# A change to a kernel

A Trainium2 kernel in raw Bass. Each change is traced through the code before it is run; then its result is given, and at the end why.

## The inputs

From the reference program:

~~~python
kernel_name = 'mk_seq_preln_d1_jaxref_r8_da3bb0'
~~~

The reference program's inputs, by name, type and shape:

~~~text
L0_attn_x: float32 [8, 512, 128]
L0_attn_Wq: float32 [128, 128]
L0_attn_bq: float32 [128]
L0_attn_Wk: float32 [128, 128]
L0_attn_bk: float32 [128]
L0_attn_Wv: float32 [128, 128]
L0_attn_bv: float32 [128]
L0_attn_Wo: float32 [128, 128]
L0_attn_bo: float32 [128]
L0_ffn_Wg_s: float32 [256, 128]
L0_ffn_Wu_s: float32 [256, 128]
L0_ffn_Wd_s: float32 [128, 256]
L0_ffn_Wg: float32 [8, 256, 128]
L0_ffn_Wu: float32 [8, 256, 128]
L0_ffn_Wd: float32 [8, 128, 256]
L0_ffn_Wr: float32 [8, 128]
L0_ffn_rb: float32 [8]
~~~

## The kernel

This version passes the check below. Parts that the changes do not touch are left out, as marked.

~~~python
from contextlib import ExitStack
import numpy as np
import concourse.bass as bass
from concourse import mybir
ALU = mybir.AluOpType
ACT = mybir.ActivationFunctionType
AX = mybir.AxisListType
F32 = mybir.dt.float32
F16 = mybir.dt.float16
U32 = mybir.dt.uint32
I32 = mybir.dt.int32
P = 128
ROWS, SEQ, DM = 8, 512, 128
HEADS, DK = 16, 8
GROUPS, PER = 4, 4
TT = SEQ // P
EXP, HID, CH = 9, 256, 2
ROUTED = EXP - 1
PAD = ROUTED + 6
EPS = 1e-5
GRID = 128.0
MAGIC_K, MAGIC_Q = 1.5 * 2.0 ** 15, 2.0 ** 15
KSCALE = 8.0
QSCALE = (GRID / KSCALE) * 30.0 / (np.sqrt(DK) * 2.0 * np.pi)
SIN_SCALE = -float(np.nextafter(np.float32(2.0 * np.pi / GRID), np.float32(0.0)))
PAIRS = HEADS // 2
SUM_ROW, BACK_ROW = 24, 25
def two_halves(hi, lo):
    bits = np.array([lo, hi], np.float16).view(np.float32)
    return float(bits[0])
TWO_MAGIC_Q = two_halves(MAGIC_Q, MAGIC_Q)
TWO_MAGIC_K = two_halves(MAGIC_K, MAGIC_K)
TWO_BACK_K = -two_halves(-MAGIC_K, -MAGIC_K)
XSCALE, WSCALE = 256.0, 64.0
HSCALE = 16.0
UNSCALE = 1.0 / (XSCALE * WSCALE)
DOWN_UNSCALE = 1.0 / (HSCALE * WSCALE)
WCOLS = 2 * HID + CH * DM
TO_WHOLE = 1.5 * 2.0 ** 23
SLOTS = 2 * GROUPS * TT
UNITS = SLOTS // 2
RING = 4
LAG = 4
LAST_SUMS = {0: 14, 2: 15}
TAIL = ROWS * SLOTS
TAIL_SUMS = {0: 14, 1: 15}
S_XT1, S_COPYX1, S_Q, S_SCALEQ, S_K, S_SCALEK, S_V = 1, 2, 3, 4, 8, 9, 11
S_QHI, S_QLO, S_KHI, S_PLACEV, S_KLO, S_KNEG = 5, 6, 10, 13, 16, 17
S_STOREQ, S_LOADQ, S_STOREK, S_LOADK = 7, 12, 18, 22
S_STATS1, S_AGGR1, S_POW1, S_APPLY1, S_ADDBO = 27, 28, 28, 29, 31
S_COPYO, S_OUT, S_RES, S_STATS2, S_AGGR2, S_POW2, S_APPLY2, S_XHI, S_XLO = 3, 6, 7, 8, 9, 9, 11, 14, 15
S_XT2, S_COPYX2, S_ROUTE, S_LOGIT, S_TANH, S_TOP, S_CHOOSE = 16, 17, 19, 20, 20, 21, 22
S_PREFIX, S_DISPATCH, S_SCATTER = 23, 24, 27
E_COPYO, E_OUT, E_RES, E_POW2, E_APPLY2, E_XS = 1, 3, 3, 4, 5, 5
E_XT2, E_COPYX2, E_ROUTE, E_LOGIT, E_TANH, E_TOP = 9, 9, 11, 11, 11, 12
E_TILES = 12
PLACE_AT = {1: 2, 3: 3, 9: 4, 11: 5, 17: 6, 19: 7}
FIRST_SHIFT = 2
PREP_FIRST, PREP_EVERY = 12, 4
ROUTE_GROUPS = [(0, 1), (2, 3), (4, 5), (6,)]
DENSE = 7
GROUP_OF = {j: g for g, rows in enumerate(ROUTE_GROUPS) for j in rows}
GTILES = [2 * TT * len(rows) + ROUTED - 1 for rows in ROUTE_GROUPS]
MAXT = max(GTILES)
MAXN = TT * max(len(rows) for rows in ROUTE_GROUPS)
XT, HR, HB, YR = 5, 5, 8, 6
BATCH = 6
BANKS = 3
def token_tile(g, j, t):
    return MAXN - TT * len(ROUTE_GROUPS[g]) + TT * ROUTE_GROUPS[g].index(j) + t
def scatter_slot(g, k):
    return SLOTS * (ROUTE_GROUPS[g][-1] + 1) + S_SCATTER + k
SCATTERS = [2 * TT * len(rows) for rows in ROUTE_GROUPS]
SHARED, SPARSE, FULL = "shared", "sparse", "full"
def plan():
    shared = [(SLOTS * (j + 1) + S_COPYX2 + 3, (SHARED, j, t, None)) for j in range(ROWS - 1) for t in range(TT)]
    sparse = [(scatter_slot(g, SCATTERS[g]) + 8, (SPARSE, g, i, None)) for g in range(len(ROUTE_GROUPS)) for i in range(GTILES[g])]
    tiles, slots = [], []
    for a in range(SLOTS + 1, TAIL, 2):
        urgent = shared and a >= SLOTS * (shared[0][1][1] + 2) + 24
        queue = shared if urgent else sparse if sparse and sparse[0][0] <= a else shared
        if queue and queue[0][0] <= a:
            tiles.append(queue.pop(0)[1])
            slots.append(a)
    late = [tile for _, tile in shared]
    dense = [(SHARED, DENSE, t, None) for t in range(TT)] + [(FULL, DENSE, t, e) for t in range(TT) for e in range(ROUTED)]
    a = TAIL
    while sparse or late or dense:
        ready = sparse and sparse[0][0] <= a
        other = not ready or (a - TAIL) % 3 == 0
        if late and other:
            tiles.append(late.pop(0))
            slots.append(a)
        elif a >= TAIL + E_TILES and dense and other:
            tiles.append(dense.pop(0))
            slots.append(a)
        elif ready:
            tiles.append(sparse.pop(0)[1])
            slots.append(a)
        a += 1
    return tiles, slots
TILES, GU_SLOT = plan()
NT = len(TILES)
def down_slots():
    out = []
    for a in GU_SLOT:
        a = a + 6
        out.append(max(a, out[-1]) if out else a)
    return out
D_SLOT = down_slots()
HID_SLOT = GU_SLOT
ROUTED_TILES = [i for i, tile in enumerate(TILES) if tile[0] == SPARSE]
RANK = {i: r for r, i in enumerate(ROUTED_TILES)}
D_MAIN = sum(a < TAIL + 2 for a in D_SLOT)
GU_MAIN = sum(a < TAIL + 2 for a in GU_SLOT)
LAST_TILE = {}
for _i, _tile in enumerate(TILES):
    LAST_TILE[_tile[:2]] = _i
END = D_SLOT[-1] + 1
def batches():
    return [(g, a, min(a + BATCH, GTILES[g])) for g in range(len(ROUTE_GROUPS)) for a in range(0, GTILES[g], BATCH)]
BATCHES = batches()
def row_slots():
    out = []
    for r, i in enumerate(ROUTED_TILES):
        g = TILES[i][1]
        a = scatter_slot(g, SCATTERS[g]) + 1
        if r >= XT:
            a = max(a, GU_SLOT[ROUTED_TILES[r - XT]] + 1)
        out.append(max(a, out[-1]) if out else a)
    return out
ROW_SLOT = row_slots()
Y_SLOT = [D_SLOT[i] + 1 for i in ROUTED_TILES]
LAST_RANK = [RANK[LAST_TILE[SPARSE, g]] for g in range(len(ROUTE_GROUPS))]
def gather_slots():
    taken = {scatter_slot(g, k) for g in range(len(ROUTE_GROUPS)) for k in range(SCATTERS[g])}
    out = []
    for g in range(len(ROUTE_GROUPS)):
        a, mine = Y_SLOT[LAST_RANK[g]] + 6, []
        while len(mine) < SCATTERS[g]:
            if a not in taken:
                mine.append(a)
                taken.add(a)
            a += 1
        out.append(mine)
    return out
GATHER_SLOT = gather_slots()
GATHERS_BEFORE = [sum(SCATTERS[:g]) for g in range(len(ROUTE_GROUPS))]
def combine_slot(g, row):
    last = GATHER_SLOT[g][2 * TT * (row + 1) - 1]
    return max(last + 3, D_SLOT[-1] + 1) if g == len(ROUTE_GROUPS) - 1 else last + 8
END = max(END, combine_slot(len(ROUTE_GROUPS) - 1, 0) + 3)
HI_ACT = [i for i, a in enumerate(HID_SLOT) if a >= TAIL + 2]
_gathering = {a for slots in GATHER_SLOT for a in slots}
LO_DVE = [i for i in HI_ACT if HID_SLOT[i] + 1 in _gathering or HID_SLOT[i] >= GATHER_SLOT[-1][0]]
HI_DVE = [i for i in range(NT) if i not in HI_ACT]
LO_POOL = [i for i in range(NT) if i not in LO_DVE]
LO_SLOT = [a + 1 if i in HI_ACT else a for i, a in enumerate(HID_SLOT)]
def at(slots):
    found = {}
    for i, a in enumerate(slots):
        found.setdefault(a, []).append(i)
    return found
GU_AT, D_AT, HID_AT, LO_AT = at(GU_SLOT), at(D_SLOT), at(HID_SLOT), at(LO_SLOT)
ROWS_AT, Y_AT = at(ROW_SLOT), at(Y_SLOT)
BATCH_AT = at([GU_SLOT[TILES.index((SPARSE, g, first, None))] - 1 for g, first, _ in BATCHES])
for _j in range(ROWS - 1):
    assert _j + 2 >= ROWS or GU_SLOT[LAST_TILE[SHARED, _j]] < SLOTS * (_j + 3) + S_XT2
def scatters_at(a):
    return [(g, k // (2 * TT), k // 2 % TT, k % 2) for g in range(len(ROUTE_GROUPS))
            for k in [a - scatter_slot(g, 0)] if 0 <= k < SCATTERS[g]]
def gathers_at(a):
    return [(g, k // (2 * TT), k // 2 % TT, k % 2) for g in range(len(ROUTE_GROUPS))
            for k, slot in enumerate(GATHER_SLOT[g]) if slot == a]
def combines_at(a):
    return [(g, row) for g, rows in enumerate(ROUTE_GROUPS) for row in range(len(rows)) if combine_slot(g, row) == a]
def combined_rows(g, row):
    return sum(len(rows) for rows in ROUTE_GROUPS[:g]) + row + 1
def prep_at(a):
    e, off = divmod(a - PREP_FIRST, PREP_EVERY)
    return e if 0 <= e < EXP and off == 0 else None
def sine_attention_moe_kernel(nc, x, wq, bq, wk, bk, wv, bv, wo, bo, wgu, wd, wr, rb, ident, out):
    with ExitStack() as ctx:
        def sb(name, shape, dt=F32):
            return ctx.enter_context(nc.sbuf_tensor(name, shape, dt))
        def ps(name, shape):
            return ctx.enter_context(nc.psum_tensor(name, shape, F32))
        def sem(name):
            return ctx.enter_context(nc.semaphore(name))
        def sems(name, n):
            return [sem(f"{name}{i}") for i in range(n)]
        def dram(name, shape, dt):
            return nc.dram_tensor(name, shape, dt, kind="Internal").ap()
        score = [ps(f"score{i}", [P, 2, SEQ]) for i in range(2)]
        o_ps, g_ps, d_ps, r_ps = (ps(n, [P, SEQ]) for n in ("o_ps", "g_ps", "d_ps", "r_ps"))
        g_banks = [g_ps[:, :], score[0][:, 0, :], score[0][:, 1, :]]
        d_banks = [d_ps[:, :], score[1][:, 0, :], score[1][:, 1, :]]
        x_all = sb("x_all", [P, ROWS * TT * DM])
        keys = [sb(f"keys{i}", [P, PAIRS, SEQ], F16) for i in range(2)]
# ... lines 200 to 231 left out
        y_sb = [sb(f"y_sb{i}", [P, DM]) for i in range(YR)]
        y_back = sb("y_back", [P, MAXN * 2, DM])
        stage = [y_back[:, :, :].rearrange("p t n -> p (t n)")[:, i * WCOLS:(i + 1) * WCOLS] for i in range(2)]
        zeros = sb("zeros", [P, 2 * DM], F16)
        logit, tanh_z = sb("logit", [P, TT, ROUTED]), sb("tanh_z", [P, TT, ROUTED])
# ... lines 237 to 239 left out
        weight = [sb(f"weight{i}", [P, MAXN, ROUTED]) for i in range(2)]
        place = [[sb(f"place{i}{c}", [P, MAXN], U32) for c in "ab"] for i in range(len(ROUTE_GROUPS))]
        share = [[sb(f"share{i}{c}", [P, MAXN]) for c in "ab"] for i in range(len(ROUTE_GROUPS))]
        expert = [sb(f"expert{i}", [P, MAXT], I32) for i in range(len(ROUTE_GROUPS))]
        spread, whole = sb("spread", [P, ROUTED]), sb("whole", [P, ROUTED])
        scan = [sb(f"scan{i}", [P, 2 * ROUTED]) for i in range(4)]
        before = sb("before", [P, ROUTED])
# ... lines 247 to 253 left out
        x_sorted = [dram(f"x_sorted{i}", (MAXT * P, 2 * DM), F16) for i in range(2)]
        y_sorted = [dram(f"y_sorted{i}", (MAXT * P, DM), F32) for i in range(2)]
        ld_x0, ld_x1, ld_x, ld_id, ld_qk, ld_wv, ld_small, ld_wo, ld_r = (
            sem(n) for n in ("ld_x0", "ld_x1", "ld_x", "ld_id", "ld_qk", "ld_wv", "ld_small", "ld_wo", "ld_r"))
        zeroed, lanes, consts, table_step = sem("zeroed"), sem("lanes"), sem("consts"), sem("table_step")
        magic_step, magic_rows, bias_ready = sem("magic_step"), sem("magic_rows"), sem("bias_ready")
        staged, w_hi_ready, w_split = sems("staged", 2), sem("w_hi_ready"), sem("w_split")
        stats_done, mv_done, var_ready, rstd_ready = (
            sems(n, 2) for n in ("stats_done", "mv_done", "var_ready", "rstd_ready"))
        xn_ready, xs_ready, x_hi_ready, pack_ready = (sem(n) for n in ("xn_ready", "xs_ready", "x_hi_ready", "pack_ready"))
        res_ready = sem("res_ready")
        xt1_done, xt_ready = sem("xt1_done"), sem("xt_ready")
        q_done, k_done, v_done = sem("q_done"), sem("k_done"), sem("v_done")
        qf_ready, kf_ready, v_ready = sem("qf_ready"), sem("kf_ready"), sem("v_ready")
        q_hi_ready, k_hi_ready = sem("q_hi_ready"), sem("k_hi_ready")
        q_split, k_split, k_negated = sem("q_split"), sem("k_split"), sem("k_negated")
        q_stored, k_stored = sem("q_stored"), sem("k_stored")
        puts_clear, puts_ready, put_done = sem("puts_clear"), sem("puts_ready"), sem("put_done")
        q_placed, k_placed, q_loaded, k_loaded = sem("q_placed"), sem("k_placed"), sem("q_loaded"), sem("k_loaded")
        scored, sined, summed = sem("scored"), sem("sined"), sem("summed")
        o_ready, y_done, x1_done = sem("o_ready"), sem("y_done"), sem("x1_done")
        xt2_done, x2t_ready = sem("xt2_done"), sem("x2t_ready")
        r_done, logit_ready, tanh_ready = sem("r_done"), sem("logit_ready"), sem("tanh_ready")
        top_step, mask_ready, weight_ready = sem("top_step"), sem("mask_ready"), sem("weight_ready")
        ranked, pos_ready, place_step, places_ready, experts_ready, shares_ready = (
            sem(n) for n in ("ranked", "pos_ready", "place_step", "places_ready", "experts_ready", "shares_ready"))
        cleared, scattered, gathered = sem("cleared"), sem("scattered"), sems("gathered", 2)
        xt_loaded, y_stored = sems("xt_loaded", XT), sems("y_stored", YR)
        gu_done, gate_ready, hid_ready, hi_by_dve, hi_by_act, lo_by_pool, lo_by_dve, down_done, d_read = (
            sem(n) for n in ("gu_done", "gate_ready", "hid_ready", "hi_by_dve", "hi_by_act", "lo_by_pool", "lo_by_dve", "down_done", "d_read"))
        half_summed, combined, out_stored = sem("half_summed"), sem("combined"), sem("out_stored")
        def x_row(b):
            return x_all[:, b * TT * DM:(b + 1) * TT * DM]
        def x_tile(b, t):
            return x_all[:, (b * TT + t) * DM:(b * TT + t + 1) * DM]
        block = ctx.enter_context(nc.Block())
        def gu_bank(i):
            return g_banks[i % BANKS] if i >= GU_MAIN else g_ps[:, :]
        def d_bank(i):
            return (d_banks[i % BANKS] if i >= D_MAIN else d_ps[:, :])[:, 0:DM]
        def weights_of(e, first, end):
            at = (ROUTED if e == 0 else e - 1) * 2 * WCOLS
            return w_all[:, at + first:at + end]
        def wait_hi(engine, i):
            if i in HI_ACT:
                engine.wait_ge(hi_by_act, HI_ACT.index(i) + 1)
            else:
                engine.wait_ge(hi_by_dve, HI_DVE.index(i) + 1)
        def wait_lo(engine, i):
            if i in LO_DVE:
                engine.wait_ge(lo_by_dve, LO_DVE.index(i) + 1)
            else:
                engine.wait_ge(lo_by_pool, LO_POOL.index(i) + 1)
        def scattered_by(g):
            return 16 * (GATHERS_BEFORE[g] + SCATTERS[g])
        @block.sync
        def _(sync):
            x_tiles = x.rearrange("b (t p) d -> p b t d", p=P)
            out_rows = out.rearrange("b (t p) d -> p b t d", p=P)
            def load_x(b, loaded):
                sync.dma_start(x_row(b).rearrange("p (t d) -> p t d", t=TT), x_tiles[:, b]).then_inc(loaded, 16)
            def store_k(n):
                sync.wait_ge(k_split, n + 1)
                sync.dma_start(k_three[:, 0:2], k_parts[:, :, :]).then_inc(k_stored, 16)
                sync.dma_start(k_three[:, 2:3], k_parts[:, 0:1, :]).then_inc(k_stored, 16)
                sync.wait_ge(k_negated, n)
                sync.dma_start(k_four[:, 0:2], k_minus[:, :, :]).then_inc(k_stored, 16)
                sync.dma_start(k_four[:, 2:4], k_minus[:, :, :]).then_inc(k_stored, 16)
            def store_q(n):
                sync.wait_ge(q_split, n + 1)
                hi, lo = (q_parts[:, i:i + 1, :] for i in range(2))
                sync.dma_start(q_four[:, 0:2], hi.broadcast_to([P, 2, SEQ])).then_inc(q_stored, 16)
                sync.dma_start(q_four[:, 2:4], lo.broadcast_to([P, 2, SEQ])).then_inc(q_stored, 16)
                sync.dma_start(q_three[:, 0:2], hi.broadcast_to([P, 2, SEQ])).then_inc(q_stored, 16)
                sync.dma_start(q_three[:, 2:3], lo).then_inc(q_stored, 16)
            def load_heads(tile, three, four, pairs, loaded):
                for i in range(2):
                    for row, n, store in ((0, 3, three), (32, 4, four)):
                        heads = store.rearrange("(j i d) g t -> i (d g) j t", j=PAIRS, i=2)
                        row += 64 * i
                        sync.dma_start(tile[row:row + DK * n, pairs, :], heads[i][:, pairs, :]).then_inc(loaded, 16)
            def load_queries(n):
                sync.wait_ge(q_stored, 64 * n)
                if n == 1:
                    sync.wait_ge(magic_rows, 2)
                load_heads(queries[n % 2], q_three, q_four, slice(0, PAIRS), q_loaded)
            def load_keys(n):
                sync.wait_ge(k_stored, 64 * n)
                load_heads(keys[n % 2], k_three, k_four, slice(0, PAIRS), k_loaded)
            def stage_weights(e):
                if e >= 2:
                    sync.wait_ge(w_split, e - 1)
                mine = stage[e % 2]
                sync.dma_start(mine[:, 0:2 * HID], wgu[e]).then_inc(staged[e % 2], 16)
                sync.dma_start(mine[:, 2 * HID:].rearrange("p (c n) -> p c n", c=CH),
                               wd[e].rearrange("(c p) n -> p c n", p=P)).then_inc(staged[e % 2], 16)
            def load_rows(r):
                _, g, tile, _ = TILES[ROUTED_TILES[r]]
                sync.wait_ge(scattered, scattered_by(g))
                if r >= XT:
                    sync.wait_ge(gu_done, ROUTED_TILES[r - XT] + 1)
                sync.dma_start_transpose(xt[r % XT][:, :, :], x_sorted[g % 2][tile * P:(tile + 1) * P, :]).then_inc(xt_loaded[r % XT], 16)
            def clear(i):
                sync.wait_ge(zeroed, 1)
                sync.dma_start(x_sorted[i].rearrange("(t p) n -> p t n", p=P),
                               zeros[:, :].unsqueeze(1).broadcast_to([P, MAXT, 2 * DM])).then_inc(cleared, 16)
            def store_y(r):
                i = ROUTED_TILES[r]
                _, g, tile, _ = TILES[i]
                if tile == 0 and g >= 2:
                    for row in range(len(ROUTE_GROUPS[g - 2])):
                        sync.wait_ge(gathered[row], 16 * 2 * TT * (g - 1))
                sync.wait_ge(d_read, i + 1)
                sync.dma_start(y_sorted[g % 2][tile * P:(tile + 1) * P, :], y_sb[r % YR][:, :]).then_inc(y_stored[r % YR], 16)
            def store_row(j, count):
                sync.wait_ge(combined, count)
                sync.dma_start(out_rows[:, j], x_row(j).rearrange("p (t d) -> p t d", t=TT)).then_inc(out_stored, 16)
            def store_last(t):
                sync.wait_ge(d_read, TILES.index((FULL, DENSE, t, ROUTED - 1)) + 1)
                sync.dma_start(out_rows[:, DENSE, t], x_tile(DENSE, t)).then_inc(out_stored, 16)
            load_x(0, ld_x0)
            sync.dma_start(wv_s[:, :], wv).then_inc(ld_wv, 16)
            sync.dma_start(bv_s[:, :], bv.partition_broadcast(P)).then_inc(ld_small, 16)
            sync.dma_start(bo_s[:, :], bo.partition_broadcast(P)).then_inc(ld_small, 16)
            sync.dma_start(rb_s[:, :], rb.partition_broadcast(P)).then_inc(ld_small, 16)
            sync.dma_start(wr_s[:, :], wr).then_inc(ld_r, 16)
            sync.dma_start(wo_s[:, :], wo).then_inc(ld_wo, 16)
            load_x(1, ld_x1)
            for a in range(END + 1):
                b, s = divmod(a, SLOTS)
                ahead = s - FIRST_SHIFT if b == 0 else s
                for r in ROWS_AT.get(a, ()):
                    load_rows(r)
                for r in Y_AT.get(a, ()):
                    store_y(r)
                if s == 2 and b + 2 < ROWS:
                    load_x(b + 2, ld_x)
                if a in (PREP_FIRST - 6, PREP_FIRST - 4):
                    stage_weights((a - PREP_FIRST + 6) // 2)
                if a in (SLOTS + 16, SLOTS + 18):
                    clear((a - SLOTS - 16) // 2)
                if b + 1 < ROWS:
                    if ahead == S_STOREQ:
                        store_q(b + 1)
                    if ahead == S_LOADQ:
                        load_queries(b + 1)
                    if ahead == S_STOREK:
                        store_k(b + 1)
                    if ahead == S_LOADK:
                        load_keys(b + 1)
                e = prep_at(a - 2)
                if e is not None and e + 2 < EXP:
                    stage_weights(e + 2)
                for g, row in combines_at(a - 2):
                    store_row(ROUTE_GROUPS[g][row], combined_rows(g, row))
                for t in range(TT):
                    if D_SLOT[TILES.index((FULL, DENSE, t, ROUTED - 1))] == a:
                        store_last(t)
            sync.wait_ge(out_stored, 16 * (ROWS - 1 + TT))
            sync.wait_ge(q_stored, 64 * (ROWS - 1))
            sync.wait_ge(k_stored, 64 * (ROWS - 1))
            for i in range(YR):
                sync.wait_ge(y_stored[i], 16 * len(range(i, len(ROUTED_TILES), YR)))
        @block.tensor
        def _(pe):
            def xt1(n):
                pe.wait_ge(xn_ready, 2 * n + 2)
                if n == 1 or n == 2:
                    pe.wait_ge(v_ready, n)
                    pe.wait_ge(q_placed, 1)
                if n >= 3:
                    pe.wait_ge(logit_ready, n - 2)
                    pe.wait_ge(pos_ready, sum(rows[-1] <= n - 3 for rows in ROUTE_GROUPS))
                for t in range(TT):
                    mm = pe.transpose(r_ps[:, t * P:(t + 1) * P], xn[:, t, :], id_s[:, :])
                mm.then_inc(xt1_done, 1)
            def project_q(n, bank):
                pe.wait_ge(xt_ready, n + 1)
                pe.matmul(bank, wq_s[:, :], xn_t[:, :], start=True, stop=True).then_inc(q_done, 1)
            def project_k(n, bank):
                if n:
                    pe.wait_ge(qf_ready, n + 1)
                if n >= 2:
                    pe.wait_ge(x1_done, n - 1)
                pe.matmul(bank, wk_s[:, :], xn_t[:, :], start=True, stop=True).then_inc(k_done, 1)
            def project_v(n, bank):
                if n:
                    pe.wait_ge(kf_ready, n + 1)
                for t in range(TT):
                    mm = pe.matmul(bank[:, t * P:(t + 1) * P], xn_t[:, t * P:(t + 1) * P], wv_s[:, :],
                                   start=True, stop=True)
                mm.then_inc(v_done, 1)
            def scores(b, u):
# ... lines 447 to 457 left out
                for i in range(2):
                    rows = slice(64 * i, 64 * i + 64)
                    mm = pe.matmul(score[h][:, i, :], keys[b % 2][rows, 2 * j + h, kt * P:(kt + 1) * P],
                                   queries[b % 2][rows, 2 * j + h, :], start=True, stop=True)
                mm.then_inc(scored, 1)
            def sum_values(b, k):
# ... lines 464 to 474 left out
            def project_out(j):
                pe.wait_ge(o_ready, j + 1)
                if j + 2 < ROWS:
                    pe.wait_ge(qf_ready, j + 3)
                else:
                    pe.wait_ge(logit_ready, j)
                    pe.wait_ge(pos_ready, sum(rows[-1] <= j - 1 for rows in ROUTE_GROUPS))
                for t in range(TT):
                    mm = pe.matmul(r_ps[:, t * P:(t + 1) * P], o_t[:, t * P:(t + 1) * P], wo_s[:, :],
                                   start=True, stop=True)
                mm.then_inc(y_done, 1)
# ... lines 486 to 497 left out
            def route(j):
                pe.wait_ge(x2t_ready, j + 1)
                x_t = x2_t[j % 2]
                for t in range(TT):
                    here = r_ps[:, t * ROUTED:(t + 1) * ROUTED]
                    hi, lo = (x_t[:, half * SEQ + t * P:half * SEQ + (t + 1) * P] for half in range(2))
                    pe.matmul(here, hi, wr_hi[:, :], start=True, stop=False)
                    pe.matmul(here, hi, wr_lo[:, :], start=False, stop=False)
                    pe.matmul(here, lo, wr_hi[:, :], start=False, stop=False)
                    mm = pe.matmul(here, lo, wr_lo[:, :], start=False, stop=True)
                mm.then_inc(r_done, 1)
# ... lines 509 to 523 left out
            def look_up(g, first, end):
                pe.wait_ge(experts_ready, g + 1)
                _, found = nc.values_load_multi_w_load_instructions(
                    expert[g][0:1, first:end], engines=[mybir.EngineType.PE], min_val=0, max_val=(ROUTED - 1) * 2 * WCOLS,
                    skip_runtime_bounds_check_because="tile_experts clamps the table")
                for k, value in enumerate(found):
                    place_of[g, first + k] = value
            def columns(i, first):
                kind, row, t, e = TILES[i]
                if kind == SPARSE:
                    return w_all[:, bass.ds(place_of[row, t] + first, P)]
                return weights_of(e + 1 if kind == FULL else 0, first, first + P)
# ... lines 536 to 572 left out
            def put_heads(bank, hi_place, lo_place, pair, halves):
                pe.matmul(bank, hi_place[:, pair, :], halves[:, 0, :], start=True, stop=False)
                pe.matmul(bank, lo_place[:, pair, :], halves[:, 1, :], start=False, stop=True).then_inc(put_done, 1)
            def put_keys(pair, bank):
                put_heads(bank, put_k_hi, put_k_lo, pair, first_k)
            def put_queries(pair, bank):
                put_heads(bank, put_q_hi, put_q_lo, pair, first_q)
# ... lines 580 to 594 left out
            pe.wait_ge(ld_wo, 16)
            for a in range(END + 1):
                b, s = divmod(a, SLOTS)
                tail = a - TAIL
# ... lines 599 to 644 left out
        def _(act):
            def copy_xt(n):
                act.wait_ge(xt1_done, n + 1)
                if n:
                    act.wait_ge(v_done, n)
                act.activation(xn_t[:, :], r_ps[:, :], ACT.Copy).then_inc(xt_ready, 1)
            def scale_q(n, bank):
                act.wait_ge(q_done, n + 1)
                if n:
                    act.wait_ge(q_split, n)
                act.activation(qf[:, :], bank, ACT.Identity, bias=bqs[:, 0:1], scale=float(QSCALE)).then_inc(qf_ready, 1)
            def scale_k(n, bank):
                act.wait_ge(k_done, n + 1)
                if n:
                    act.wait_ge(k_split, n)
                act.activation(kf[:, :], bank, ACT.Identity, bias=bks[:, 0:1], scale=KSCALE).then_inc(kf_ready, 1)
            def sine(b, u):
                k = u // 2
                act.wait_ge(scored, b * SLOTS + u + 1)
                if b or k >= RING:
                    act.wait_ge(summed, b * UNITS + k - RING + 1)
                act.activation(attn[k % RING][:, 2 * (u % 2):2 * (u % 2) + 2, :], score[u % 2][:, :, :], ACT.Sin,
                               scale=SIN_SCALE).then_inc(sined, 1)
            def copy_o(j):
                act.wait_ge(summed, j * UNITS + UNITS)
                if j:
                    act.wait_ge(y_done, j)
                act.activation(o_t[:, :], o_ps[:, :], ACT.Copy).then_inc(o_ready, 1)
            def copy_x2(j):
                act.wait_ge(xt2_done, j + 1)
                act.activation(x2_t[j % 2][:, :], r_ps[:, :].bitcast(F16), ACT.Copy).then_inc(x2t_ready, 1)
            def tanh_half(j):
                act.wait_ge(logit_ready, j + 1)
                act.activation(tanh_z[:, :, :], logit[:, :, :], ACT.Tanh, scale=0.5).then_inc(tanh_ready, 1)
            def silu(i):
                act.wait_ge(gu_done, i + 1)
                if i >= 2:
                    act.wait_ge(hid_ready, i - 1)
                act.activation(gate[i % 2][:, :], gu_bank(i)[:, 0:HID], ACT.Silu, scale=UNSCALE).then_inc(gate_ready, 1)
            def hidden_hi(i):
                act.wait_ge(hid_ready, i + 1)
                act.wait_ge(down_done, i - HB + 1)
                act.activation(hid_hi[i % HB][:, :], hid[i % HR][:, :], ACT.Copy).then_inc(hi_by_act, 1)
# ... lines 688 to 700 left out
            for pair, bank in enumerate((r_ps[:, :], score[1][:, 1, :])):
                act.wait_ge(put_done, 3 + pair)
                act.activation(queries[0][:, pair, :], bank, ACT.Identity, bias=q_rest[:, 0:1], scale=1.0).then_inc(q_placed, 1)
            for a in range(END + 1):
                b, s = divmod(a, SLOTS)
                tail = a - TAIL
# ... lines 707 to 735 left out
        def _(dve):
            def norm_stats(n, which):
                for t in range(TT):
                    ins = dve.bn_stats(stats[which][:, t, :], x_tile(n, t))
                ins.then_inc(stats_done[which], 1)
            def norm_aggr(n, which):
                dve.wait_ge(stats_done[which], n + 1)
                for t in range(TT):
                    ins = dve.bn_aggr(mv[which][:, t, :], stats[which][:, t, :])
                ins.then_inc(mv_done[which], 1)
                dve.wait_ge(mv_done[which], n + 1)
                if which == 0:
                    dve.tensor_scalar(var_eps[0][:, :], mv[0][:, :, 1], EPS, None, ALU.add).then_inc(var_ready[0], 1)
                else:
                    dve.tensor_scalar(var_eps[1][:, :], mv[1][:, :, 1], EPS, 1.0 / XSCALE ** 2, ALU.add, ALU.mult).then_inc(var_ready[1], 1)
            def norm_first(n, tiles):
                dve.wait_ge(rstd_ready[0], n + 1)
                if n:
                    dve.wait_ge(xt1_done, n)
                for t in tiles:
                    ins = dve.tensor_scalar(xn[:, t, :], x_tile(n, t), mv[0][:, t, 0:1], rstd[0][:, t:t + 1], ALU.subtract, ALU.mult)
                ins.then_inc(xn_ready, 1)
            def norm_second(n, tiles):
                dve.wait_ge(rstd_ready[1], n + 1)
                for t in tiles:
                    ins = dve.tensor_scalar(xs[:, t, :], x_tile(n, t), mv[1][:, t, 0:1], rstd[1][:, t:t + 1], ALU.subtract, ALU.mult)
                ins.then_inc(xs_ready, 1)
            def place_v(n, bank):
                dve.wait_ge(v_done, n + 1)
                for t in range(TT):
                    src = bank[:, t * P:(t + 1) * P].rearrange("p (a j d) -> p a j d", a=PER, j=GROUPS)
                    bias = bv_s[:, :].rearrange("p (a j d) -> p a j d", a=PER, j=GROUPS)
                    base = vals[n % 2][:, t, :]
                    dst = bass.AP(base.tensor, base.offset, [base.ap[0], [32, PER], [PER * 32 + DK, GROUPS], [1, DK]])
                    ins = dve.tensor_tensor(dst, src, bias, ALU.add)
                ins.then_inc(v_ready, 1)
            def q_hi(n):
                dve.wait_ge(qf_ready, n + 1)
                if n >= 2:
                    dve.wait_ge(q_stored, 64 * (n - 1))
                halves = q_parts if n else first_q
                dve.tensor_copy(halves[:, 0, :], qf[:, :]).then_inc(q_hi_ready, 1)
            def q_lo(n):
                dve.wait_ge(q_hi_ready, n + 1)
                halves = q_parts if n else first_q
                dve.tensor_tensor(halves[:, 1, :], qf[:, :], halves[:, 0, :], ALU.subtract).then_inc(q_split, 1)
            def k_hi(n):
                dve.wait_ge(kf_ready, n + 1)
                if n >= 2:
                    dve.wait_ge(k_stored, 64 * (n - 1))
                halves = k_parts if n else first_k
                dve.tensor_copy(halves[:, 0, :], kf[:, :]).then_inc(k_hi_ready, 1)
            def k_lo(n):
                dve.wait_ge(k_hi_ready, n + 1)
                halves = k_parts if n else first_k
                dve.tensor_tensor(halves[:, 1, :], kf[:, :], halves[:, 0, :], ALU.subtract).then_inc(k_split, 1)
            def k_neg(n):
                dve.wait_ge(k_split, n + 1)
                dve.tensor_scalar(k_minus[:, :, :], k_parts[:, :, :], -1.0, None, ALU.mult).then_inc(k_negated, 1)
            def put(matrix, first, step, n, skip, sign):
                flat = matrix.rearrange("p j m -> p (j m)")
                dst = bass.AP(flat.tensor, flat.offset + first, [flat.ap[0], [64, HEADS], [step, DK], [skip, n]])
                src = id_s[:, :].rearrange("p (h d) -> p h d", d=DK).unsqueeze(3).broadcast_to([P, HEADS, DK, n])
                return dve.tensor_scalar(dst, src, sign, None, ALU.mult)
            def place_keys(pair, bank):
                dve.wait_ge(put_done, 1 + pair if pair < 2 else 2 * pair + 1)
                dve.tensor_scalar(keys[0][:, pair, :], bank, k_rest[:, 0:1], None, ALU.add).then_inc(k_placed, 1)
            def place_queries(pair, bank):
                dve.wait_ge(put_done, 2 * pair + 2)
                dve.tensor_scalar(queries[0][:, pair, :], bank, q_rest[:, 0:1], None, ALU.add).then_inc(q_placed, 1)
            def magic_queries(par):
                dve.memset(queries[par][:, :, :].rearrange("p h t -> p (h t)").bitcast(F32), TWO_MAGIC_Q).then_inc(magic_rows, 1)
            def magic_keys(par):
                dve.tensor_copy(keys[par][:, :, :].rearrange("p h t -> p (h t)").bitcast(F32),
                                magic[:, 0:1].broadcast_to([P, PAIRS * SEQ // 2])).then_inc(magic_rows, 1)
            def split_weights(e):
                dve.wait_ge(w_hi_ready, e + 1)
                dve.scalar_tensor_tensor(out=weights_of(e, WCOLS, 2 * WCOLS), in0=stage[e % 2], scalar=WSCALE, in1=weights_of(e, 0, WCOLS),
                                         op0=ALU.mult, op1=ALU.subtract).then_inc(w_split, 1)
            def residual(j):
                dve.wait_ge(y_done, j + 1)
                dve.wait_ge(res_ready, j + 1)
                dve.tensor_tensor(x_row(j), r_ps[:, :], x_row(j), ALU.add).then_inc(x1_done, 1)
                dve.wait_ge(x1_done, j + 1)
            def pack_hi(j):
                dve.wait_ge(xs_ready, 2 * j + 2)
                if j == 0:
                    dve.wait_ge(consts, 3)
                if j >= 4:
                    dve.wait_ge(scattered, scattered_by(GROUP_OF[j - 4]))
                    dve.wait_ge(xt2_done, j - 3)
                dve.tensor_copy(x_pack[j % 4][:, :, 0:DM], xs[:, :, :]).then_inc(x_hi_ready, 1)
            def pack_lo(j):
                dve.wait_ge(x_hi_ready, j + 1)
                mine = x_pack[j % 4]
                dve.tensor_tensor(mine[:, :, DM:2 * DM], xs[:, :, :], mine[:, :, 0:DM], ALU.subtract).then_inc(pack_ready, 1)
            def logits(j):
                dve.wait_ge(r_done, j + 1)
                bias = rb_s[:, :].unsqueeze(1).broadcast_to([P, TT, ROUTED])
                dve.scalar_tensor_tensor(out=logit[:, :, :], in0=r_ps[:, 0:TT * ROUTED].rearrange("p (t e) -> p t e", t=TT),
                                         scalar=UNSCALE, in1=bias, op0=ALU.mult, op1=ALU.add).then_inc(logit_ready, 1)
            def top_two(j):
                step = 4 * j
                dve.wait_ge(tanh_ready, j + 1)
                dve.tensor_scalar(prob[:, :, 0:ROUTED], tanh_z[:, :, :], 0.5 * DOWN_UNSCALE, 0.5 * DOWN_UNSCALE, ALU.mult, ALU.add).then_inc(top_step, 1)
                dve.wait_ge(top_step, step + 1)
                for t in range(TT):
                    ins = dve.max(top8[:, t, :], prob[:, t, 0:ROUTED])
                ins.then_inc(top_step, 1)
                dve.wait_ge(top_step, step + 2)
                dve.tensor_copy(wanted[:, :, 0:2], top8[:, :, 0:2]).then_inc(top_step, 1)
            def choose(j):
                g = GROUP_OF.get(j, len(ROUTE_GROUPS))
                t0 = token_tile(g, j, 0) if j in GROUP_OF else 0
                step = 4 * j
# ... lines 851 to 855 left out
                if j in GROUP_OF:
                    dve.tensor_scalar(mask[g % 2][:, t0:t0 + TT, :], rest[:, :, 0:ROUTED], -1.5, None, ALU.is_lt).then_inc(mask_ready, 1)
                dve.scalar_tensor_tensor(out=weight[g % 2][:, t0:t0 + TT, :], in0=rest[:, :, 0:ROUTED], scalar=-1.5,
                                         in1=prob[:, :, 0:ROUTED], op0=ALU.is_lt, op1=ALU.mult).then_inc(weight_ready, 1)
            def settle(g, k):
                dve.wait_ge(place_step, 13 * g + k)
            def parts(g):
# ... lines 863 to 866 left out
                settle(g, 1)
                dve.tensor_scalar(whole[:, :], spread[:, :], TO_WHOLE, None, ALU.add).then_inc(place_step, 1)
                settle(g, 2)
                dve.tensor_scalar(scan[0][:, ROUTED:], whole[:, :], TO_WHOLE, None, ALU.subtract).then_inc(place_step, 1)
                settle(g, 3)
                for k in range(3):
# ... lines 873 to 879 left out
            def places(g):
                tiles = slice(token_tile(g, ROUTE_GROUPS[g][0], 0), MAXN)
                dve.wait_ge(pos_ready, g + 1)
                dve.scalar_tensor_tensor(out=chosen[:, tiles, :], in0=pos[:, tiles, :], scalar=1.0, in1=mask[g % 2][:, tiles, :],
                                         op0=ALU.add, op1=ALU.mult).then_inc(place_step, 1)
                settle(g, 8)
                dve.tensor_reduce(far[:, tiles], chosen[:, tiles, :], AX.X, ALU.max)
                dve.tensor_reduce(both[:, tiles], chosen[:, tiles, :], AX.X, ALU.add).then_inc(place_step, 1)
                settle(g, 9)
                dve.scalar_tensor_tensor(out=place[g][0][:, tiles], in0=both[:, tiles], scalar=-1.0, in1=far[:, tiles],
                                         op0=ALU.add, op1=ALU.subtract)
                dve.tensor_scalar(place[g][1][:, tiles], far[:, tiles], -1.0, None, ALU.add).then_inc(places_ready, 1)
            def tile_experts(g):
                nt = GTILES[g]
                ends = scan[3][0:1, ROUTED:].unsqueeze(1).broadcast_to([1, nt, ROUTED])
                dve.tensor_tensor(started[0:1, 0:nt, :], ends, tile_no[0:1, 0:nt].unsqueeze(2).broadcast_to([1, nt, ROUTED]), ALU.is_le).then_inc(place_step, 1)
                settle(g, 10)
                dve.tensor_reduce(passed[0:1, 0:nt], started[0:1, 0:nt, :], AX.X, ALU.add).then_inc(place_step, 1)
                settle(g, 11)
                dve.tensor_scalar(expert[g][0:1, 0:nt], passed[0:1, 0:nt], float(ROUTED - 1), float(2 * WCOLS), ALU.min, ALU.mult).then_inc(experts_ready, 1)
            def shares(g):
                t0 = token_tile(g, ROUTE_GROUPS[g][0], 0)
                tiles, n = slice(t0, MAXN), MAXN - t0
                w = weight[g % 2][:, tiles, :]
                dve.tensor_tensor(is_far[:, tiles, :], chosen[:, tiles, :], far[:, tiles].unsqueeze(2).broadcast_to([P, n, ROUTED]), ALU.is_equal).then_inc(place_step, 1)
                settle(g, 12)
                dve.tensor_tensor(far_w[:, tiles, :], is_far[:, tiles, :], w, ALU.mult).then_inc(place_step, 1)
                settle(g, 13)
                dve.tensor_tensor(near_w[:, tiles, :], w, far_w[:, tiles, :], ALU.subtract).then_inc(shares_ready, 1)
                dve.tensor_reduce(share[g][1][:, tiles], far_w[:, tiles, :], AX.X, ALU.add)
                dve.wait_ge(shares_ready, 2 * g + 1)
                dve.tensor_reduce(share[g][0][:, tiles], near_w[:, tiles, :], AX.X, ALU.add).then_inc(shares_ready, 1)
            def hidden(i):
                dve.wait_ge(gate_ready, i + 1)
                if i >= HR:
                    wait_lo(dve, i - HR)
                dve.scalar_tensor_tensor(out=hid[i % HR][:, :], in0=gu_bank(i)[:, HID:2 * HID], scalar=UNSCALE * HSCALE, in1=gate[i % 2][:, :],
                                         op0=ALU.mult, op1=ALU.mult).then_inc(hid_ready, 1)
                if i in HI_ACT:
                    return
                dve.wait_ge(hid_ready, i + 1)
                if i >= HB:
                    dve.wait_ge(down_done, i - HB + 1)
                dve.tensor_copy(hid_hi[i % HB][:, :], hid[i % HR][:, :]).then_inc(hi_by_dve, 1)
            def hidden_lo(i):
                wait_hi(dve, i)
                dve.tensor_tensor(hid_lo[i % HB][:, :], hid[i % HR][:, :], hid_hi[i % HB][:, :], ALU.subtract).then_inc(lo_by_dve, 1)
            def read_down(i):
                kind, row, t, e = TILES[i]
                dve.wait_ge(down_done, i + 1)
                here = d_bank(i)
                if kind == SPARSE:
                    r = RANK[i]
                    if r >= YR:
                        dve.wait_ge(y_stored[r % YR], 16 * (r // YR))
                    dve.tensor_copy(y_sb[r % YR][:, :], here).then_inc(d_read, 1)
                    return
                if kind == FULL:
                    dve.wait_ge(weight_ready, ROWS)
                    dve.wait_ge(d_read, TILES.index((FULL, row, t, e - 1) if e else (SHARED, row, t, None)) + 1)
                    scale = weight[len(ROUTE_GROUPS) % 2][:, t, e:e + 1]
                else:
                    dve.wait_ge(x1_done, row + 1)
                    scale = DOWN_UNSCALE
                dve.scalar_tensor_tensor(out=x_tile(row, t), in0=here, scalar=scale, in1=x_tile(row, t), op0=ALU.mult, op1=ALU.add).then_inc(d_read, 1)
            def combine(g, row, c):
                j = ROUTE_GROUPS[g][row]
                if c == 0:
                    dve.wait_ge(gathered[row], 16 * 2 * TT * (g + 1))
                    dve.wait_ge(d_read, LAST_TILE[SHARED, j] + 1)
                    dve.wait_ge(shares_ready, 2 * g + 2)
                else:
                    dve.wait_ge(half_summed, combined_rows(g, row))
                for t in range(TT):
                    tile = token_tile(g, j, t)
                    ins = dve.scalar_tensor_tensor(out=x_tile(j, t), in0=y_back[:, row * 2 * TT + 2 * t + c, :], scalar=share[g][c][:, tile:tile + 1],
                                                   in1=x_tile(j, t), op0=ALU.mult, op1=ALU.add)
                ins.then_inc(combined if c else half_summed, 1)
            for matrix in (put_k_hi, put_k_lo, put_q_hi, put_q_lo):
                dve.memset(matrix.rearrange("p j m -> p (j m)").bitcast(F32), 0.0).then_inc(puts_clear, 1)
            dve.wait_ge(ld_x0, 16)
            norm_stats(0, 0)
            norm_aggr(0, 0)
            dve.wait_ge(ld_id, 16)
            dve.tensor_tensor(magic_sum[:, :], id_s[:, SUM_ROW:SUM_ROW + 1], id_s[:, 64 + SUM_ROW:64 + SUM_ROW + 1], ALU.add)
            dve.tensor_tensor(magic_back[:, :], id_s[:, BACK_ROW:BACK_ROW + 1], id_s[:, 64 + BACK_ROW:64 + BACK_ROW + 1], ALU.add).then_inc(magic_step, 1)
            dve.wait_ge(magic_step, 1)
            dve.tensor_tensor(q_rest[:, :], magic_sum[:, :], magic_back[:, :], ALU.add)
            dve.tensor_tensor(k_rest[:, :], magic_sum[:, :], magic_back[:, :], ALU.subtract)
            dve.tensor_scalar(two_back[:, :], magic_back[:, :], TWO_BACK_K, None, ALU.mult).then_inc(magic_step, 1)
            norm_first(0, (0, 1))
            norm_first(0, (2, 3))
            dve.wait_ge(magic_step, 2)
            dve.tensor_scalar(q_rest[:, :], q_rest[:, :], MAGIC_Q, None, ALU.mult)
            dve.tensor_scalar(k_rest[:, :], k_rest[:, :], MAGIC_K, None, ALU.mult)
            dve.scalar_tensor_tensor(out=magic[:, :], in0=magic_sum[:, :], scalar=TWO_MAGIC_K, in1=two_back[:, :],
                                     op0=ALU.mult, op1=ALU.subtract).then_inc(magic_step, 1)
            dve.wait_ge(puts_clear, 4)
            put(put_k_hi, 0, 3, 2, 2, 1.0)
            put(put_k_hi, 32, 4, 2, 2, -1.0)
            put(put_k_lo, 1, 3, 1, 1, 1.0)
            put(put_k_lo, 33, 4, 2, 2, -1.0)
            put(put_q_hi, 0, 3, 2, 1, 1.0)
            put(put_q_hi, 32, 4, 2, 1, 1.0)
            put(put_q_lo, 2, 3, 1, 1, 1.0)
            put(put_q_lo, 34, 4, 2, 1, 1.0).then_inc(puts_ready, 1)
            dve.wait_ge(magic_step, 3)
            k_hi(0)
            k_lo(0)
            q_hi(0)
            q_lo(0)
            place_keys(0, g_ps[:, :])
            place_keys(1, d_ps[:, :])
            dve.wait_ge(ld_small, 48)
            dve.wait_ge(consts, 1)
            place_v(0, score[1][:, 0, :])
            for a in range(END + 1):
                b, s = divmod(a, SLOTS)
                tail = a - TAIL
# ... lines 999 to 1076 left out
                    norm_second(ROWS - 1, (2, 3))
                if tail == E_XS:
                    pack_hi(ROWS - 1)
                    pack_lo(ROWS - 1)
                if tail == E_LOGIT:
                    logits(ROWS - 1)
                if tail == E_TOP:
                    top_two(ROWS - 1)
                    choose(ROWS - 1)
                e = prep_at(a - 1)
                if e is not None:
                    split_weights(e)
                for g, row in combines_at(a):
                    combine(g, row, 0)
                for g, row in combines_at(a - 1):
                    combine(g, row, 1)
        @block.gpsimd
        def _(pool):
            def inv_sqrt(n, which):
                pool.wait_ge(var_ready[which], n + 1)
                pool.tensor_tensor(rstd[which][:, :], var_eps[which][:, :], minus_half[:, :], ALU.pow).then_inc(rstd_ready[which], 1)
            def add_bo(n):
                pool.wait_ge(xn_ready, 2 * n + 2)
                row = x_row(n).rearrange("p (t d) -> p t d", t=TT)
                pool.tensor_tensor(row, row, bo_s[:, :].unsqueeze(1).broadcast_to([P, TT, DM]), ALU.add).then_inc(res_ready, 1)
            def weights_hi(e):
                pool.wait_ge(staged[e % 2], 32 * (e // 2 + 1))
                pool.tensor_scalar(weights_of(e, 0, WCOLS), stage[e % 2], WSCALE, 1.0, ALU.mult, ALU.mult).then_inc(w_hi_ready, 1)
            def hidden_lo(i):
                wait_hi(pool, i)
                pool.tensor_tensor(hid_lo[i % HB][:, :], hid[i % HR][:, :], hid_hi[i % HB][:, :], ALU.subtract).then_inc(lo_by_pool, 1)
            def scatter(g, row, t, c):
                j = ROUTE_GROUPS[g][row]
                tile = token_tile(g, j, t)
                if (row, t, c) == (0, 0, 0):
                    pool.wait_ge(places_ready, g + 1)
                    pool.wait_ge(cleared, 32)
                pool.indirect_dma_start(out=x_sorted[g % 2], out_offset=bass.IndirectOffsetOnAxis(ap=place[g][c][:, tile:tile + 1], axis=0),
                                        in_=x_pack[j % 4][:, t, :], in_offset=None).then_inc(scattered, 16)
            def gather(g, row, t, c):
                j = ROUTE_GROUPS[g][row]
                tile = token_tile(g, j, t)
                if (row, t, c) == (0, 0, 0):
                    for i in range(YR):
                        pool.wait_ge(y_stored[i], 16 * len(range(i, LAST_RANK[g] + 1, YR)))
                    if g:
                        pool.wait_ge(combined, combined_rows(g - 1, len(ROUTE_GROUPS[g - 1]) - 1))
                pool.indirect_dma_start(out=y_back[:, row * 2 * TT + 2 * t + c, :], out_offset=None, in_=y_sorted[g % 2],
                                        in_offset=bass.IndirectOffsetOnAxis(ap=place[g][c][:, tile:tile + 1], axis=0)).then_inc(gathered[row], 16)
            pool.memset(minus_half[:, :], -0.5)
            pool.memset(vals[0][:, :, :], 0.0)
            pool.memset(vals[1][:, :, :], 0.0).then_inc(consts, 1)
            pool.wait_ge(consts, 1)
            inv_sqrt(0, 0)
            pool.wait_ge(xn_ready, 2)
            pool.memset(wanted[:, :, :], -1.0)
            pool.memset(prob[:, :, :], -1.0)
            for i in range(2):
                pool.memset(mask[i][:, :, :], 0.0)
            for k in range(4):
                pool.memset(scan[k][:, :], 0.0)
            pool.memset(ones[:, :], 1.0)
            pool.memset(zeros[:, :], 0.0).then_inc(zeroed, 1)
            pool.iota(tile_no[:, :], [[1, MAXT]], base=0, channel_multiplier=0, allow_small_or_imprecise_dtypes=True)
            pool.iota(lane[:, :], [[1, P]], base=0, channel_multiplier=-1, allow_small_or_imprecise_dtypes=True).then_inc(lanes, 1)
            inv_sqrt(1, 0)
            pool.wait_ge(lanes, 1)
            pool.tensor_scalar(upper[:, :], lane[:, :], 0.0, 1.0, ALU.is_gt, ALU.mult)
            pool.wait_ge(ld_id, 16)
            pool.tensor_scalar(id16[:, :], id_s[:, :], 1.0, 1.0, ALU.mult, ALU.mult).then_inc(consts, 1)
            pool.wait_ge(ld_r, 16)
            pool.tensor_scalar(wr64[:, :], wr_s[:, :], WSCALE, 1.0, ALU.mult, ALU.mult).then_inc(table_step, 1)
            pool.wait_ge(table_step, 1)
            pool.tensor_scalar(wr_hi[:, :], wr64[:, :], 1.0, 1.0, ALU.mult, ALU.mult).then_inc(table_step, 1)
            pool.wait_ge(table_step, 2)
            pool.tensor_tensor(wr_lo[:, :], wr64[:, :], wr_hi[:, :], ALU.subtract).then_inc(consts, 1)
            pool.wait_ge(ld_small, 48)
            add_bo(0)
            add_bo(1)
            for a in range(END + 1):
                b, s = divmod(a, SLOTS)
                for i in LO_AT.get(a, ()):
                    if i in LO_POOL:
                        hidden_lo(i)
                if 1 <= b < ROWS and s == S_POW2:
                    inv_sqrt(b - 1, 1)
                if a - TAIL == E_POW2:
                    inv_sqrt(ROWS - 1, 1)
                if b + 2 < ROWS:
                    if s == S_POW1:
                        inv_sqrt(b + 2, 0)
                    if s == S_ADDBO:
                        add_bo(b + 2)
                e = prep_at(a)
                if e is not None:
                    weights_hi(e)
                for which in scatters_at(a):
# ... lines 1174 to 1176 left out
def kernel(L0_attn_x, L0_attn_Wq, L0_attn_bq, L0_attn_Wk, L0_attn_bk, L0_attn_Wv, L0_attn_bv, L0_attn_Wo, L0_attn_bo,
# ... lines 1178 to 1180 left out
    order = np.arange(DM).reshape(PER, GROUPS, DK).transpose(1, 0, 2).reshape(-1)
    gate = np.concatenate([np.asarray(L0_ffn_Wg_s)[None], np.asarray(L0_ffn_Wg)]).transpose(0, 2, 1)
    up = np.concatenate([np.asarray(L0_ffn_Wu_s)[None], np.asarray(L0_ffn_Wu)]).transpose(0, 2, 1)
    down = np.concatenate([np.asarray(L0_ffn_Wd_s)[None], np.asarray(L0_ffn_Wd)]).transpose(0, 2, 1)
    arrays = {
        "x": np.asarray(L0_attn_x),
# ... lines 1187 to 1196 left out
    args = [nc.dram_tensor(n, a.shape, mybir.dt.from_np(a.dtype), kind="ExternalInput").ap() for n, a in arrays.items()]
    out = nc.dram_tensor("out", (ROWS, SEQ, DM), F32, kind="ExternalOutput").ap()
# ... lines 1199 to 1201 left out
~~~

## The check

Each version is built for the chip and then run in the instruction-level simulator with its race detector on. The run must end, and the outputs must be finite and agree with the reference within bounds. A version can fail by a data race, a semaphore race, a deadlock, NaN or inf, wrong values, a read of memory that it has not written, or a refusal by the build. The simulator fills memory that was never written with NaN and refuses most reads of bytes that still belong to an earlier tile.

## Change 1, to the kernel above

~~~diff
--- before.py
+++ after.py
@@ -57,7 +57,7 @@
 PLACE_AT = {1: 2, 3: 3, 9: 4, 11: 5, 17: 6, 19: 7}
 FIRST_SHIFT = 2
 PREP_FIRST, PREP_EVERY = 12, 4
-ROUTE_GROUPS = [(0, 1), (2, 3), (4, 5), (6,)]
+ROUTE_GROUPS = [(0,), (1, 2), (3, 4), (5, 6)]
 DENSE = 7
 GROUP_OF = {j: g for g, rows in enumerate(ROUTE_GROUPS) for j in rows}
 GTILES = [2 * TT * len(rows) + ROUTED - 1 for rows in ROUTE_GROUPS]
@@ -149,7 +149,7 @@
 def combine_slot(g, row):
     last = GATHER_SLOT[g][2 * TT * (row + 1) - 1]
     return max(last + 3, D_SLOT[-1] + 1) if g == len(ROUTE_GROUPS) - 1 else last + 8
-END = max(END, combine_slot(len(ROUTE_GROUPS) - 1, 0) + 3)
+END = max(END, combine_slot(len(ROUTE_GROUPS) - 1, len(ROUTE_GROUPS[-1]) - 1) + 3)
 HI_ACT = [i for i, a in enumerate(HID_SLOT) if a >= TAIL + 2]
 _gathering = {a for slots in GATHER_SLOT for a in slots}
 LO_DVE = [i for i in HI_ACT if HID_SLOT[i] + 1 in _gathering or HID_SLOT[i] >= GATHER_SLOT[-1][0]]
@@ -304,6 +304,8 @@
                 engine.wait_ge(lo_by_dve, LO_DVE.index(i) + 1)
             else:
                 engine.wait_ge(lo_by_pool, LO_POOL.index(i) + 1)
+        def gathered_by(g, row):
+            return 16 * 2 * TT * sum(len(rows) > row for rows in ROUTE_GROUPS[:g + 1])
         def scattered_by(g):
             return 16 * (GATHERS_BEFORE[g] + SCATTERS[g])
         @block.sync
@@ -362,7 +364,7 @@
                 _, g, tile, _ = TILES[i]
                 if tile == 0 and g >= 2:
                     for row in range(len(ROUTE_GROUPS[g - 2])):
-                        sync.wait_ge(gathered[row], 16 * 2 * TT * (g - 1))
+                        sync.wait_ge(gathered[row], gathered_by(g - 2, row))
                 sync.wait_ge(d_read, i + 1)
                 sync.dma_start(y_sorted[g % 2][tile * P:(tile + 1) * P, :], y_sb[r % YR][:, :]).then_inc(y_stored[r % YR], 16)
             def store_row(j, count):
@@ -945,7 +947,7 @@
             def combine(g, row, c):
                 j = ROUTE_GROUPS[g][row]
                 if c == 0:
-                    dve.wait_ge(gathered[row], 16 * 2 * TT * (g + 1))
+                    dve.wait_ge(gathered[row], gathered_by(g, row))
                     dve.wait_ge(d_read, LAST_TILE[SHARED, j] + 1)
                     dve.wait_ge(shares_ready, 2 * g + 2)
                 else:
@@ -1121,7 +1123,7 @@
                         pool.wait_ge(y_stored[i], 16 * len(range(i, LAST_RANK[g] + 1, YR)))
                     if g:
                         pool.wait_ge(combined, combined_rows(g - 1, len(ROUTE_GROUPS[g - 1]) - 1))
-                pool.indirect_dma_start(out=y_back[:, row * 2 * TT + 2 * t + c, :], out_offset=None, in_=y_sorted[g % 2],
+                pool.indirect_dma_start(out=y_back[:, row * 2 * TT + 2 * t + c, :], out_offset=None, in_=y_sorted[g % 2][0:GTILES[g] * P, :],
                                         in_offset=bass.IndirectOffsetOnAxis(ap=place[g][c][:, tile:tile + 1], axis=0)).then_inc(gathered[row], 16)
             pool.memset(minus_half[:, :], -0.5)
             pool.memset(vals[0][:, :, :], 0.0)
~~~

### Trace

1. Hunks.
 - `ROUTE_GROUPS` becomes [(0,), (1, 2), (3, 4), (5, 6)]. Derived: GTILES [15, 23, 23, 23], SCATTERS [8, 16, 16, 16], MAXN 8, MAXT 23, and all slots.
 - `END` takes the last group's last row.
 - New `gathered_by(g, row)`.
 - `store_y` waits on it for g-2.
 - `combine` waits on it.
 - The gather's `in_` narrows to `0:GTILES[g] * P` of `y_sorted[g % 2]`.

2. Slots. Scatters: 59..66, 123..138, 187..202, 251..266. Running `plan()`: row 0 shared at 53..59, g0 at 75..103, rows 1 and 2 at 105..111 and 117..123, g1 at 147..183 and 193..199, row 3 at 185..191, row 4 at 201..207, g2 at 211..247, row 5 at 249..255. In the tail g2 ends at 261, row 6 at 263, g3 runs 275..308, dense ends at 326. The printed assert needs LAST_TILE below 112, 144, 176, 208, 240, 272; the values are 59, 111, 123, 191, 207, 255, so it holds.

3. Gathers skip taken slots: g0 at 116..122 and 139 (123 is a scatter); g1 212..227; g2 274..289; g3 321..336. Combines: 147; 227 and 235; 289 and 297; then max(331, 333)=333 and 339. END = 342, so `combines_at(a - 1)` at 340 and `store_row` at 341 both run. The final wait of 16*(7+4) is met.

4. Do the gather counts fit? Row 0 gains 128 per group, row 1 only from g1 on. `gathered_by(1,1)`=128, (2,1)=256, (3,1)=384, (3,0)=512: exact. `store_y` for g2 waits gathered[0]≥128; for g3, 256 and 128. Could a later group's increments fill a count? A group's first gather waits `combined` ≥ 1, 3, 5, and those combines already waited for the full earlier counts. Closed.

5. Does the pool deadlock on those waits? DVE finishes the combines at 148, 236, 298, before gathers at 212, 274, 321. y_stored needs sync slots 110, 206, 268, 315, all before the gathers. Low halves for tiles before 274 and 321 are issued on the pool earlier, except those that go to DVE because HID+1 is a gather slot, such as those at HID 273 or 320. No cycle.

6. Is unwritten DRAM read? g0 stores 15 tiles of `y_sorted[0]`; an unsliced source would span 23. `y_sorted[g % 2][0:GTILES[g] * P, :]` ends at row 1920, all stored. 512 tokens in two experts need at most 8+7=15 tiles, so indices stay inside.

7. `x_sorted[0]` reuse: scatter(2) waits `places_ready` 3, raised by DVE in block 5 (about slot 184), after hidden of g0 tiles (through 103), which needed their loads. For g3, block 7 (about 248) follows g1's 199. The same chain keeps one `scattered` semaphore from being filled early: its targets are 128, 384, 640, 896.

8. `x_pack[j % 4]`: `pack_hi(7)` now waits `scattered_by(2)`=640; those scatters end at 202 and the pack is at 261. `pack_hi(5)` and `pack_hi(6)` wait 384. Rows 5 and 6 use parts 1 and 2, which nobody overwrites.

9. `y_back` aliases `stage`, and g0 gathers earlier. Weight splitting ends on DVE at 45; the first gather waits y_stored, which follows DVE's d_read at 109. Ordered. Expert lookup at 74 waits `experts_ready`, also after slot 45.

10. `r_ps`: ranks(0) now falls in block 1. The next transpose, `xt1(3)`, waits `pos_ready` for groups with last row ≤ 0, that is 1. Rows 2 and 4 follow alike; `project_out(7)` waits 4.

11. One-row group at g=0: token tiles 4..7 are used by choose, places, shares, scatter and combine alike. Masks are zeroed at start. The bodies of ranks and parts are partly left out; the old last group also had one row.

12. Banks: GU_MAIN becomes 83, so tile 84 reuses `g_ps` two tiles after 82. gate_up's wait is left out. For the down banks the old plan had D_MAIN 75, with 74 and 75 both in `d_ps`, so that code met a closer reuse; the new D_MAIN 79 reuses after three (78, 81). The Trainium skill's PSUM page says an unordered same-bank access by two engines is an error, so this is the least visible spot, but no printed line shows a fault.

13. Combine against shared: row 6's down is at 269, combine at 339; `d_read` waits are already satisfied in DVE order.

14. No fault found. The riskiest new access is the g0 gather from a partly filled `y_sorted[0]`, closed by the indices staying inside 15 tiles and the y_stored waits. The forecast is a pass, with gate_up's unseen wait as the residual risk.

Verdict before the run: it passes the check (chance of passing: 80 in 100).

### Result

The version passed the check. It also gave the right result on a Trainium2 chip.

## Why change 1 passed

A near version deadlocked:

~~~text
DeadlockException: Deadlock detected!
simulate(): machine quiescent with 13 timeline(s) still parked — deadlock:
  Core 0: DVE waits for PL, PL waits for DVE.
  Core 0: DVE is stuck at I-15048 (EventSemaphore, just before kernel.py:955): gathered1 (Sem178) is 128 and must be >= 256. PL I-16367 (DMACopy, kernel.py:1124) would add 16, but comes 77 instructions after I-16237, where PL is stuck; 15 more instructions would add to it.
  Core 0: PL is stuck at I-16237 (TensorTensor, kernel.py:1107): hi_by_dve (Sem193) is 71 and must be >= 72. DVE I-15069 (TensorCopy, kernel.py:923) would add 1, but comes 16 instructions after I-15048, where DVE is stuck; 11 more instructions would add to it.
[cut]
~~~

From that version to this one:

~~~diff
--- before.py
+++ after.py
@@ -150,5 +150,5 @@
     last = GATHER_SLOT[g][2 * TT * (row + 1) - 1]
     return max(last + 3, D_SLOT[-1] + 1) if g == len(ROUTE_GROUPS) - 1 else last + 8
-END = max(END, combine_slot(len(ROUTE_GROUPS) - 1, 0) + 3)
+END = max(END, combine_slot(len(ROUTE_GROUPS) - 1, len(ROUTE_GROUPS[-1]) - 1) + 3)
 HI_ACT = [i for i, a in enumerate(HID_SLOT) if a >= TAIL + 2]
 _gathering = {a for slots in GATHER_SLOT for a in slots}
@@ -305,4 +305,6 @@
             else:
                 engine.wait_ge(lo_by_pool, LO_POOL.index(i) + 1)
+        def gathered_by(g, row):
+            return 16 * 2 * TT * sum(len(rows) > row for rows in ROUTE_GROUPS[:g + 1])
         def scattered_by(g):
             return 16 * (GATHERS_BEFORE[g] + SCATTERS[g])
@@ -363,5 +365,5 @@
                 if tile == 0 and g >= 2:
                     for row in range(len(ROUTE_GROUPS[g - 2])):
-                        sync.wait_ge(gathered[row], 16 * 2 * TT * (g - 1))
+                        sync.wait_ge(gathered[row], gathered_by(g - 2, row))
                 sync.wait_ge(d_read, i + 1)
                 sync.dma_start(y_sorted[g % 2][tile * P:(tile + 1) * P, :], y_sb[r % YR][:, :]).then_inc(y_stored[r % YR], 16)
@@ -946,5 +948,5 @@
                 j = ROUTE_GROUPS[g][row]
                 if c == 0:
-                    dve.wait_ge(gathered[row], 16 * 2 * TT * (g + 1))
+                    dve.wait_ge(gathered[row], gathered_by(g, row))
                     dve.wait_ge(d_read, LAST_TILE[SHARED, j] + 1)
                     dve.wait_ge(shares_ready, 2 * g + 2)
@@ -1122,5 +1124,5 @@
                     if g:
                         pool.wait_ge(combined, combined_rows(g - 1, len(ROUTE_GROUPS[g - 1]) - 1))
-                pool.indirect_dma_start(out=y_back[:, row * 2 * TT + 2 * t + c, :], out_offset=None, in_=y_sorted[g % 2],
+                pool.indirect_dma_start(out=y_back[:, row * 2 * TT + 2 * t + c, :], out_offset=None, in_=y_sorted[g % 2][0:GTILES[g] * P, :],
                                         in_offset=bass.IndirectOffsetOnAxis(ap=place[g][c][:, tile:tile + 1], axis=0)).then_inc(gathered[row], 16)
             pool.memset(minus_half[:, :], -0.5)
~~~

The change makes the first group one row, so row 1 gathers nothing in group 0. The easiest break is the count in `combine`: the old formula `16 * 2 * TT * (g + 1)` assumes every row index gathers in every group up to g. `gathered_by` counts only groups with `len(rows) > row`, so group 1, row 1 waits for 128, exactly what its 8 gathers add.

The near version's DVE stands at that wait: `gathered1` "is 128 and must be >= 256". The next additions are group 2's row 1 gathers, from slot 282. Pool must first pass a `hidden_lo` needing `hi_by_dve` at 72. That is tile 71, at slot 237 by hand plan, while DVE is stuck in the combine at slot 235. Hence the cycle. The row is read from the index in `gathered1` and the group from these counts; the message prints semaphores, instructions and code lines, not the group.

The same formula in `store_y` would have asked `gathered[1]` for 256 before group 3's stores, where group 1 has given 128 (not run). `gathered_by(g - 2, row)` asks 128. The rule comes from the code: a wait may ask only for increments that are issued without passing that wait. In the passing kernel before the change, the only one-row group was last, so g + 1 was right wherever it was used.

The trace in hindsight. The forecast was right. Step 4 decided it: `gathered_by(1,1)`=128, (2,1)=256, (3,1)=384 and (3,0)=512 recount correctly, and its `combined` chain 1, 3, 5 keeps later gathers from filling an earlier count. Step 5's slot order holds, but it is the same in the near version, so it is the count of step 4 that removes the cycle the near run shows. 

Step 14 ranks a different place, the group 0 gather, as riskiest; the printed near failure lies in the count of step 4. Steps 7, 9, 10 and 11 lean partly on loop or helper lines left out, and step 12 leaves `gate_up`'s wait open. The simulator pass found no race in that schedule; the reported chip run gave the right result.

To carry over. When groups that share per-row semaphores are regrouped to unequal sizes, recount each wait's target from the groups that actually contain that row, and check that no increment it needs is issued behind an engine waiting on the waiter.
